# A change to a kernel

A Trainium2 kernel in raw Bass. Each change is traced through the code before it is run; then its result is given, and at the end why.

## The inputs

From the reference program:

~~~python
kernel_name = 'mk_seq_postln_d1_jaxref_r4_7253f3'
~~~

The reference program's inputs, by name, type and shape:

~~~text
L0_attn_x: float32 [8, 1024, 256]
L0_attn_Wq: float32 [256, 256]
L0_attn_bq: float32 [256]
L0_attn_Wk: float32 [256, 256]
L0_attn_bk: float32 [256]
L0_attn_Wv: float32 [256, 256]
L0_attn_bv: float32 [256]
L0_attn_Wo: float32 [256, 256]
L0_attn_bo: float32 [256]
L0_attn_ln_g: float32 [256]
L0_attn_ln_b: float32 [256]
L0_ffn_ln1_g: float32 [256]
L0_ffn_ln1_b: float32 [256]
L0_ffn_w1: float32 [1024, 256]
L0_ffn_b1: float32 [1024]
L0_ffn_ln2_g: float32 [1024]
L0_ffn_ln2_b: float32 [1024]
L0_ffn_w2: float32 [256, 1024]
L0_ffn_b2: float32 [256]
~~~

## The kernel

This version passes the check below. Parts that the changes do not touch are left out, as marked.

~~~python
from contextlib import ExitStack
import numpy as np
import concourse.bass as bass
from concourse import mybir
F32 = mybir.dt.float32
F32R = mybir.dt.float32r
ALU = mybir.AluOpType
ACT = mybir.ActivationFunctionType
AX_X = mybir.AxisListType.X
P = 128
EPS = 1e-5
ROUNDER = 1.5 * 2.0 ** 23
# ... lines 13 to 18 left out
NVEC = _at
SEEDED = (0, 1)
ATTEND_AT = (2, 3, 2, 0, 3, 2, 0, 3)
ROW = {"bq": 0, "bv": 1, "bo": 2, "b2": 3}
def wait_for(eng, semaphore, count):
    if not isinstance(count, int) or count > 0:
        eng.wait_ge(semaphore, count)
def both_halves(nc, x_tok, x_chan, wq, wk, wv, wo, w1, w2, vecs_d, rows_d, ident_d, mask_d, x1_scratch, out):
    NB, _, T, C = x_tok.shape
    N = T * P
    CH = C // P
    D = 16
    HEADS = C // D
    PAIRS = T // 2
# ... lines 33 to 38 stand in the diff
    TB = 4
    TOK = TB * P
    NK = NB * T // TB
# ... lines 42 to 51 left out
    with ExitStack() as ctx:
        def sb(name, shape, dt=F32):
            return ctx.enter_context(nc.sbuf_tensor(name, shape, dt))
        def sem(name):
            return ctx.enter_context(nc.semaphore(name))
        ring = ctx.enter_context(nc.psum_tensor("ring", [P, 4, 512], F32))
        ff_yps = ctx.enter_context(nc.psum_tensor("qps_sps_aps_then_y", [P, TB, 512], F32))
        qps, sps, aps = ff_yps[:, 0], ff_yps[:, 1], ff_yps[:, 2:4]
        vecs = sb("vecs", [P, NVEC])
        rows = sb("rows", [P, len(ROW), C])
# ... lines 62 to 67 left out
        xt = sb("xt", [P, 2, T, C])
# ... lines 69 to 72 left out
        w_hi, w_lo = sb("w_hi", [P, 2, CH, C], F32R), sb("w_lo", [P, 2, CH, C], F32R)
        wv_full, wo_full = sb("wv_full", [P, CH, C]), sb("wo_full", [P, CH, C])
# ... lines 75 to 79 left out
        bq_parts = sb("bq_parts", [P, 2, C], F32R)
        mask = sb("mask", [P, P])
        part = sb("part", [P, P], F32R)
        u_row = sb("u_row", [P, C])
        c_row = sb("c_row", [P, C])
# ... lines 85 to 109 left out
        eps = sb("eps", [P, T])
        rsZ = sb("rsZ", [P, T])
        nmr = sb("nmr", [P, T])
# ... lines 113 to 118 stand in the diff
                                                ("ff_flat", "ff_g_safe", "ff_g_all", "ff_g_inv", "ff_rho", "ff_sig"))
        ff_gain1 = sb("ff_gain1", [P, CH])
        ff_rs1 = sb("ff_rs1", [P, TB])
# ... lines 122 to 132 left out
        def dying(name, shape, dt=F32):
            return early.enter_context(nc.sbuf_tensor(name, shape, dt))
        w_raw = dying("w_raw", [P, 4, CH, C])
        xc = dying("xc", [P, CH, N])
        more = dying("more", [P, XB * TB * (C + 1) - 2 * CH * N])
        xc_hi, xc_lo, qw = [None] * 2, [None] * 2, [None] * 2
        xc_hi[0] = dying("xc_hi0", [P, CH, N], F32R)
        xc_lo[0] = dying("xc_lo0", [P, CH, N], F32R)
# ... lines 141 to 143 left out
        xc_hi[1] = dying("xc_hi1", [P, CH, N], F32R)
        xc_lo[1] = dying("xc_lo1", [P, CH, N], F32R)
        ek = dying("ek", [P, CH, N])
# ... lines 147 to 159 left out
        ff_yc = sb("ff_yc_over_xt_lo", [P, TB, C])
        ff_accp, ff_accd = sb("ff_accp_over_xt_lo", [P, TOK]), sb("ff_accd_over_xt_lo", [P, TOK])
        xt_in = [sem(f"xt_in{n}") for n in range(2)]
# ... lines 163 to 169 stand in the diff
        w_scaled = sem("w_scaled")
        w_high = [sem(f"w_high{n}") for n in range(4)]
        w_ready = [sem(f"w_ready{n}") for n in range(4)]
        bq_hi_ok, bq_ready = sem("bq_hi_ok"), sem("bq_ready")
# ... lines 174 to 178 left out
        rows_mm = sem("rows_mm")
        rows_ok = sem("rows_ok")
        xc_hi_ok, xc_lo_ok = sem("xc_hi_ok"), sem("xc_lo_ok")
        xt_hi_ok, xt_lo_ok, xt_c_ok = sem("xt_hi_ok"), sem("xt_lo_ok"), sem("xt_c_ok")
        k_mm, k_max, k_maxb, k_bias, k_exp = (sem(s) for s in ("k_mm", "k_max", "k_maxb", "k_bias", "k_exp"))
# ... lines 184 to 219 left out
        def q_bank(v):
            return aps[:, 1] if v % 2 == 0 else qps
# ... lines 222 to 227 left out
        f_raw = w_raw[:].rearrange("p n a c -> p (n a c)")
# ... lines 229 to 233 left out
        def ff_bank(k, m):
            return ring[:, (USES * k + FIRST_AT[m]) % RING]
        def ff_ht_bank(k, c):
            return ring[:, (USES * k + HT_AT[c]) % RING]
        def ff_sum_bank(k):
            return ring[:, (USES * k + SUM_AT) % RING]
# ... lines 240 to 258 stand in the diff
                    return
                wait_for(sp, z_ok, T * (b - 1))
                sp.dma_start(xt[:, b % 2], x_tok[b]).then_inc(xt_in[b % 2], 16)
            def store(b):
                if not 0 <= b < NB:
                    return
                for g in range(NG):
                    sp.wait_ge(x1_ok, T * b + GROUP * (g + 1))
                    sp.dma_start(x1_scratch[b, :, g * GROUP:(g + 1) * GROUP], z[:, g * GROUP:(g + 1) * GROUP]
                                 ).then_inc(x1_out, 16)
            def ff_load(k):
                sp.dma_start(ff_x1[:, k % XB], x1_scratch[k // 2, :, (k % 2) * TB:(k % 2 + 1) * TB]
                             ).then_inc(ff_x1_in[k % XB], 16)
            def ff_load_over(k):
                sp.wait_ge(ff_n_ok, TB * (k - XB + 1))
                sp.wait_ge(ff_x1c_ok, PIECES * (k - XB + 1))
                ff_load(k)
            def ff_store(k):
# ... lines 277 to 289 stand in the diff
                    sp.dma_start(f_raw, w2.rearrange("p a f -> p (a f)")).then_inc(f_in, 16)
                tok_load(b + 1)
                if b == 0:
                    sp.wait_ge(rows_mm, 1)
                    sp.dma_start(f_raw, w1.rearrange("p a f -> p (a f)")).then_inc(f_in, 16)
            sp.wait_ge(x1_out, 16 * NG * (NB - 2))
            sp.wait_ge(f_tern, 8)
            sp.wait_ge(xc_lo_ok, CH * NB)
            for k in range(XB):
                ff_load(k)
            store(NB - 2)
            ff_load_over(XB)
            store(NB - 1)
            sp.wait_ge(x1_out, 16 * NG * NB)
# ... lines 304 to 309 left out
            for g in range(2):
                sp.wait_ge(l_act, g + 2)
                if g == 1:
                    sp.wait_ge(l_dve, 1)
                sp.dma_start(out[NB - 1, :, T - TB + 2 * g:T - TB + 2 * g + 2], ff_z[:, (NK - 1) % 2, 2 * g:2 * g + 2]
                             ).then_inc(ff_o_out[(NK - 1) % 2], 16)
            sp.wait_ge(ff_o_out[0], 8 * NK)
            sp.wait_ge(ff_o_out[1], 8 * NK + 16)
        @block.gpsimd
        def _(pool):
            nc.gpsimd.memset(nhalf[:], -0.5).then_inc(half_ok, 1)
            for n, value in enumerate((ROUNDER + 1.0, 2.0, -1.0)):
                nc.gpsimd.memset(tern_bias[:, n:n + 1], value).then_inc(half_ok, 1)
            def chan_lo(b, c):
                if not 1 <= b < NB:
# ... lines 325 to 331 stand in the diff
                if not 0 <= b < NB:
                    return
                ts = slice(g * GROUP, (g + 1) * GROUP)
                pool.wait_ge(xt_hi_ok, b + 1)
                wait_for(pool, xe_mm, b)
                nc.gpsimd.tensor_tensor(xt_lo[:, ts], xt[:, b % 2, ts], xt_hi[:, ts].bitcast(F32), ALU.subtract
                                        ).then_inc(xt_lo_ok, 1)
                pool.wait_ge(xt_lo_ok, NG * b + g + 1)
            def tok_c(b, g):
                if not 0 <= b < NB:
                    return
                ts = slice(g * GROUP, (g + 1) * GROUP)
                pool.wait_ge(xt_lo_ok, NG * b + g + 1)
                if b == 0:
                    pool.wait_ge(rows_ok, 2)
                nc.gpsimd.tensor_tensor(xt[:, b % 2, ts], xt[:, b % 2, ts],
                                        c_row[:].rearrange("p (o c) -> p o c", o=1).to_broadcast([P, GROUP, C]),
                                        ALU.add).then_inc(xt_c_ok, 1)
                pool.wait_ge(xt_c_ok, NG * b + g + 1)
            def q_normalise(b, g):
                if not 0 <= b < NB:
                    return
                pool.wait_ge(q_inv, NG * b + g + 1)
                v = qw[b % 2][:, g * GROUP:(g + 1) * GROUP].rearrange("p t (h d) -> p (t h) d", d=D)
                nc.gpsimd.tensor_tensor(
                    v, v, qinv[:, g].rearrange("p (h o) -> p h o", o=1).to_broadcast([P, GROUP * HEADS, D]),
                    ALU.mult).then_inc(q_norm, 1)
                pool.wait_ge(q_norm, NG * b + g + 1)
            def attention_rstd(b, g):
# ... lines 361 to 364 left out
                nc.gpsimd.tensor_tensor(veA[:, gs], mvA[:, gs, 1], eps[:, gs], ALU.add).then_inc(a_eps, 1)
                pool.wait_ge(a_eps, NG * b + g + 1)
                nc.gpsimd.tensor_tensor(rsA[:, gs], veA[:, gs], nhalf[:, gs], ALU.pow).then_inc(a_rstd, 1)
            def norm_rstd(b, g):
# ... lines 369 to 375 left out
                nc.gpsimd.tensor_tensor(veZ[:, gs], vaZ[:, gs], eps[:, gs], ALU.add).then_inc(z_eps, 1)
# ... lines 377 to 391 left out
            def ff_norm_rstd(k):
# ... lines 393 to 396 left out
                nc.gpsimd.tensor_tensor(ff_rs1[:], ff_x1[:, k % XB, :, C], nhalf[:, 0:TB], ALU.pow).then_inc(ff_n_rstd, 1)
            def ff_hidden_rstd(k):
# ... lines 399 to 401 left out
                nc.gpsimd.tensor_tensor(ff_rsH[:], ff_var[:], nhalf[:, 0:TB], ALU.pow).then_inc(ff_r_rstd, 1)
            def ff_out_rstd(k):
# ... lines 404 to 407 left out
                nc.gpsimd.tensor_tensor(ff_rsZ[:], ff_veZ[:], nhalf[:, 0:TB], ALU.pow).then_inc(ff_z_rstd, 1)
            def ff_keep_residual(k, piece):
# ... lines 410 to 418 left out
                nc.gpsimd.tensor_tensor(ff_x1c[:, k % 2, ts], ff_x1[:, k % XB, ts, 0:C],
                                        ff_c_row[:].rearrange("p (o c) -> p o c", o=1).to_broadcast([P, n, C]),
                                        ALU.add).then_inc(ff_x1c_ok, 1)
            def ff_square_sum(k, m):
# ... lines 423 to 429 left out
                a = ff_sq[:, 0] if m == 1 else ff_accp[:]
                nc.gpsimd.tensor_tensor(ff_accp[:], a, ff_sq[:, m], ALU.add).then_inc(ff_sum_p, 1)
# ... lines 432 to 440 stand in the diff
                if b in (2, 5):
                    ternary_round(b // 5, 0)
                q_normalise(b, 1)
                chan_lo(b + 2, 0)
                tok_lo(b, 0)
                tok_lo(b, 1)
                attention_rstd(b - 1, 0)
                tok_c(b, 0)
                chan_lo(b + 2, 1)
                tok_c(b, 1)
# ... lines 451 to 506 left out
            for g in range(2):
                pool.wait_ge(l_eps, g + 1)
                nc.gpsimd.tensor_tensor(l_rs[:, 2 * g:2 * g + 2], l_ve[:, 2 * g:2 * g + 2], nhalf[:, 0:2], ALU.pow
                                        ).then_inc(l_rstd, 1)
        @block.scalar
        def _(act):
# ... lines 513 to 521 stand in the diff
                               ).then_inc(w_high[n], 1)
            def fold_wo():
                act.wait_ge(w_in[3], 16)
                act.wait_ge(v_in, 16)
                for c in range(CH):
                    nc.scalar.activation(lnb_wo[:, c], wo_full[:, c], ACT.Copy, scale=vec("ln_b", c)
                                         ).then_inc(w_scaled, 1)
                act.wait_ge(w_scaled, CH)
                for c in range(CH):
                    nc.scalar.activation(wo_full[:, c], wo_full[:, c], ACT.Copy, scale=vec("ln_g", c)
                                         ).then_inc(w_scaled, 1)
            def tok_hi(b):
                if not 0 <= b < NB:
                    return
                act.wait_ge(xt_in[b % 2], 16 * (b // 2 + 1))
                wait_for(act, xe_mm, b)
                nc.scalar.copy(xt_hi[:], xt[:, b % 2]).then_inc(xt_hi_ok, 1)
            def q_exponent(b, g):
                if not 0 <= b < NB:
                    return
                act.wait_ge(q_sub, PAIRS * b + 2 * (g + 1))
                v = qw[b % 2][:, g * GROUP:(g + 1) * GROUP]
                nc.scalar.activation(v, v, ACT.Exp).then_inc(q_exp, 1)
            def k_exponent(b, c):
# ... lines 546 to 551 stand in the diff
                                     ACT.Exp, bias=kbias[:, c:c + 1], accum_out=esum[:, c:c + 1]
                                     ).then_inc(k_exp, 1)
            def q_bias(b, v):
                if not 1 <= b < NB:
                    return
                act.wait_ge(q_sub, PAIRS * b + v - 1)
                if b == 1 and v == 0:
                    act.wait_ge(bq_in, 16)
                if v == 0:
                    wait_for(act, y_out, T * (b - 2))
                nc.scalar.copy(q_bank(v).rearrange("p (a c) -> p a c", c=C),
                               rows[:, ROW["bq"]].rearrange("p (o c) -> p o c", o=1).to_broadcast([P, 2, C])
                               ).then_inc(q_seed, 1)
            def state_copy(b):
# ... lines 566 to 568 left out
                nc.scalar.copy(xe[:].rearrange("p a c -> p (a c)"), sps).then_inc(xe_ok, 1)
            def product_out(b, t):
# ... lines 571 to 575 left out
                nc.scalar.copy(z[:, t, 0:C], a_bank(b, t)[:, P:P + C]).then_inc(y_out, 1)
            def state_out(b):
# ... lines 578 to 580 left out
                nc.scalar.copy(st[:].rearrange("p a c -> p (a c)"), sps[:, 0:C]).then_inc(st_ok, 1)
            def projected_high(b):
# ... lines 583 to 585 left out
                nc.scalar.copy(r_hi[:], r_f[:]).then_inc(r_hi_ok, 1)
            def pt_high(b, n):
                if not 0 <= b < NB:
                    return
                act.wait_ge(pt_tr, PAIRS * b + n + 1)
                g, c = n // CH, n % CH
                wait_for(act, ap_mm, T * (b - 1) + GROUP * (g + 1))
                nc.scalar.copy(pt_hi[:, c, g * 512:(g + 1) * 512], ring[:, n]).then_inc(pt_hi_ok, 1)
            def et_high(b, n):
                if not 0 <= b < NB:
                    return
                act.wait_ge(et_tr, PAIRS * b + n + 1)
                nc.scalar.copy(et_hi[:, 2 * n:2 * n + 2].rearrange("p t c -> p (t c)"), ring[:, n]
                               ).then_inc(et_hi_ok, 1)
# ... lines 600 to 652 left out
            def ff_square_and_high(k, m):
# ... lines 654 to 657 left out
                if n == 0:
                    act.wait_ge(pt_tr, PAIRS * NB)
                if n == FC // 2:
                    act.wait_ge(et_tr, PAIRS * NB)
# ... lines 662 to 667 left out
                nc.scalar.copy(ff_a_hi[:, m % DEPTH], ff_bank(k, m)).then_inc(ff_hi_ok, 1)
# ... lines 669 to 674 left out
            def ff_normalise_out(k, ts):
                if not 0 <= k < NK:
                    return
                act.wait_ge(ff_z_nmr, k + 1)
# ... lines 679 to 695 stand in the diff
                q_bias(b + 1, 1)
                squares(b - 2, 1)
                state_out(b - 1)
# ... lines 699 to 701 left out
                k_exponent(b, 0)
                chan_hi(b + 2)
                tok_hi(b)
                product_out(b - 1, 0)
                q_exponent(b + 1, 0)
# ... lines 707 to 868 left out
        def _(dve):
            nc.vector.memset(ones[:], 1.0).then_inc(consts, 1)
            nc.vector.memset(part[:].bitcast(F32), 2.0 / P).then_inc(consts, 1)
            def split_lo(out, full, hi):
                return nc.vector.tensor_tensor(out, full, hi.bitcast(F32), ALU.subtract)
            def weight_low(n):
                dve.wait_ge(w_high[n], 1)
                w = w_raw[:, n].rearrange("p a c -> p (a c)")
                hi, lo = (v[:, n].rearrange("p a c -> p (a c)") for v in (w_hi, w_lo))
                split_lo(lo, w, hi).then_inc(w_ready[n], 1)
            def split_vectors():
                dve.wait_ge(v_in, 16)
                nc.vector.tensor_copy(vparts[:, :, 0], vecs[:]).then_inc(v_hi_ok, 1)
                dve.wait_ge(v_hi_ok, 1)
                split_lo(vparts[:, :, 1], vecs[:], vparts[:, :, 0]).then_inc(v_ready, 1)
            def q_maximum(b, v):
                if not 0 <= b < NB:
                    return
                dve.wait_ge(q_mm, PAIRS * b + v + 1)
                nc.vector.tensor_reduce(qmx[:, v % 2], q_bank(v).rearrange("p (h d) -> p h d", d=D), AX_X, ALU.max
                                        ).then_inc(q_max, 1)
            def q_centre(b, v):
                if not 0 <= b < NB:
                    return
                dve.wait_ge(q_max, PAIRS * b + v + 1)
                nc.vector.tensor_tensor(
                    qw[b % 2][:, 2 * v:2 * v + 2].rearrange("p t (h d) -> p (t h) d", d=D),
                    q_bank(v).rearrange("p (h d) -> p h d", d=D),
                    qmx[:, v % 2].rearrange("p (h o) -> p h o", o=1).to_broadcast([P, 2 * HEADS, D]),
                    ALU.subtract).then_inc(q_sub, 1)
            def q_denominator(b, g):
                if not 0 <= b < NB:
                    return
                dve.wait_ge(q_exp, NG * b + g + 1)
                nc.vector.tensor_reduce(qsum[:, g], qw[b % 2][:, g * GROUP:(g + 1) * GROUP].rearrange(
                    "p t (h d) -> p (t h) d", d=D), AX_X, ALU.add).then_inc(q_sum, 1)
            def q_inverse(b, g):
                if not 0 <= b < NB:
                    return
                dve.wait_ge(q_sum, NG * b + g + 1)
                nc.vector.reciprocal(qinv[:, g], qsum[:, g]).then_inc(q_inv, 1)
# ... lines 910 to 936 left out
            def k_maximum(b, c):
                if not 0 <= b < NB:
                    return
                dve.wait_ge(k_mm, CH * b + c + 1)
                nc.vector.tensor_reduce(kmx[:, c:c + 1], ring[:, 2 * c:2 * c + 2].rearrange(
                    "p a n -> p (a n)"), AX_X, ALU.max).then_inc(k_max, 1)
                dve.wait_ge(k_max, CH * b + c + 1)
                nc.vector.tensor_tensor(kbm[:, c:c + 1], kmx[:, c:c + 1], vec("bk", c), ALU.add
                                        ).then_inc(k_maxb, 1)
                dve.wait_ge(k_maxb, CH * b + c + 1)
                nc.vector.tensor_tensor(kbias[:, c:c + 1], vec("bk", c), kbm[:, c:c + 1], ALU.subtract
                                        ).then_inc(k_bias, 1)
# ... lines 949 to 1015 left out
            def pt_low(b, n):
                if not 0 <= b < NB:
                    return
                dve.wait_ge(pt_hi_ok, PAIRS * b + n + 1)
                g, c = n // CH, n % CH
                seg = slice(g * 512, (g + 1) * 512)
                split_lo(pt_lo[:, c, seg], ring[:, n], pt_hi[:, c, seg]).then_inc(pt_lo_ok, 1)
            def et_low(b, n):
                if not 0 <= b < NB:
                    return
                dve.wait_ge(et_hi_ok, PAIRS * b + n + 1)
                split_lo(et_lo[:, 2 * n:2 * n + 2].rearrange("p t c -> p (t c)"), ring[:, n],
                         et_hi[:, 2 * n:2 * n + 2].rearrange("p t c -> p (t c)")).then_inc(et_lo_ok, 1)
            def ff_split_gain():
# ... lines 1030 to 1120 left out
            def ff_residual(k, ts):
                if not 0 <= k < NK:
                    return
                for t in ts:
                    dve.wait_ge(ff_x1c_ok, PIECES * k + t * PIECES // TB + 1)
                    nc.vector.scalar_tensor_tensor(
                        out=ff_z[:, k % 2, t], in0=ff_yc[:, t], scalar=ff_gain[:, t:t + 1], in1=ff_x1c[:, k % 2, t],
                        op0=ALU.mult, op1=ALU.add).then_inc(ff_z_ok, 1)
# ... lines 1129 to 1134 left out
            def ff_out_variance(k):
# ... lines 1136 to 1142 left out
                nc.vector.tensor_scalar(ff_veZ[:], ff_mvZ[:, :, 1], EPS, None, ALU.add).then_inc(ff_z_eps, 1)
            def last_variance(g):
# ... lines 1145 to 1150 left out
                nc.vector.tensor_scalar(l_ve[:, ts], l_mv[:, ts, 1], EPS, None, ALU.add).then_inc(l_eps, 1)
            def last_shift(g):
                ts = slice(2 * g, 2 * g + 2)
# ... lines 1154 to 1156 left out
            def ff_out_shift(k):
                if not 0 <= k < NK:
                    return
                dve.wait_ge(ff_z_rstd, k + 1)
# ... lines 1161 to 1195 stand in the diff
                state(b - 1)
                if b in (2, 5):
                    ternary_scales(b // 5)
                q_inverse(b, 0)
                q_maximum(b + 1, 0)
                k_maximum(b, 0)
                projected(b - 1)
                q_centre(b + 1, 0)
# ... lines 1204 to 1213 stand in the diff
                product_stats(b - 1, 0)
                q_centre(b + 1, 2)
                q_maximum(b + 1, 3)
                q_centre(b + 1, 3)
                product_stats(b - 1, 1)
                product_stats(b - 1, 2)
                q_denominator(b + 1, 0)
                product_stats(b - 1, 3)
                product_stats(b - 1, 4)
                pt_low(b, 0)
                out_variance(b - 1, 0)
                pt_low(b, 1)
                product_stats(b - 1, 5)
                product_stats(b - 1, 6)
                et_low(b, 0)
                et_low(b, 1)
                product_stats(b - 1, 7)
                pt_low(b, 2)
                pt_low(b, 3)
                q_denominator(b + 1, 1)
# ... lines 1234 to 1241 stand in the diff
            state(NB - 2)
            q_inverse(NB - 1, 0)
            k_maximum(NB - 1, 0)
# ... lines 1245 to 1247 left out
            k_maximum(NB - 1, 1)
            ff_sum_columns()
            q_inverse(NB - 1, 1)
# ... lines 1251 to 1373 left out
            nc.vector.tensor_scalar(ff_z[:, (NK - 1) % 2, 3], ff_z[:, (NK - 1) % 2, 3], l_rs[:, 3:4], l_shift[:, 3:4],
                                    ALU.mult, ALU.add).then_inc(l_dve, 1)
# ... lines 1376 to 1382 stand in the diff
                for dst, src in ((sps[:, 0:C], wo_full), (aps[:, 0, 0:C], lnb_wo[:])):
                    for c in range(CH):
                        last = nc.tensor.matmul(dst, ones[:], src[:, c], start=(c == 0), stop=(c == CH - 1))
                last.then_inc(rows_mm, 1)
            def weight_sums(n):
                pe.wait_ge(f_abs, 2 * n + 2)
                pe.wait_ge(y_out, T * (3 * n) + 7)
                for h in range(2):
                    last = nc.tensor.matmul(aps[:, 0, 0:1], ones[:], wabs[:, n, h:h + 1], start=(h == 0), stop=(h == 1))
                last.then_inc(f_sum, 1)
            def ternary_bias():
                pe.wait_ge(v_ready, 1)
                pe.wait_ge(f_tern, 4)
                pe.wait_ge(q_sub, PAIRS * NB)
                j = VEC["ln1_b"][0]
                for m in range(FC):
                    for c in range(CH):
                        last = nc.tensor.matmul(qps[:, 2 * m:2 * m + 2], t1[:, c, m * P:(m + 1) * P],
                                                vparts[:, j + c], start=(m == 0 and c == 0), stop=(c == CH - 1),
                                                skip_group_check=True)
                last.then_inc(f_bias, 1)
            def ternary_rows(first, last):
# ... lines 1405 to 1407 left out
                for n in range(first, last):
                    h, m = n // FC, n % FC
                    for piece in range(2):
                        j = VEC[("ln2_g", "ln2_b")[h]][0] + m
                        mm = nc.tensor.matmul(
                            qps[:, h * C:(h + 1) * C], vparts[:, j, piece:piece + 1].to_broadcast([P, P]),
                            t2[:, m], start=(n == 0 and piece == 0),
# ... lines 1415 to 1425 stand in the diff
                if b >= 1 and v in SEEDED:
# ... lines 1427 to 1442 stand in the diff
            pe.wait_ge(w_ready[1], 1)
            def k_product(b, m, h):
                if not 0 <= b < NB:
                    return
                pe.wait_ge(xc_lo_ok, CH * (b + 1))
                wait_for(pe, et_lo_ok, PAIRS * (b - 1) + 2 * m + h + 1)
                n = 0
                for c in range(CH):
                    ms, ns = slice(m * P, (m + 1) * P), slice(h * 512, (h + 1) * 512)
                    for w, a in split3(w_hi[:, 1, c, ms], w_lo[:, 1, c, ms],
                                       xc_hi[b % 2][:, c, ns], xc_lo[b % 2][:, c, ns]):
                        last = nc.tensor.matmul(ring[:, 2 * m + h], w, a, start=(n == 0), stop=(n == 5))
                        n += 1
                if h == 1:
                    last.then_inc(k_mm, 1)
            def state_product(b):
# ... lines 1459 to 1461 left out
                if b == 0:
                    pe.wait_ge(w_in[2], 16)
                for d in range(CH):
                    ds = slice(d * P, (d + 1) * P)
                    for a in range(CH):
                        last = nc.tensor.matmul(sps[:, d * C + d * P:d * C + (d + 1) * P], xe[:, a, ds],
                                                wv_full[:, a, ds], start=(d == 0 and a == 0), stop=(a == CH - 1),
                                                skip_group_check=True)
                last.then_inc(s_mm, 1)
            def state_transpose(b):
# ... lines 1472 to 1474 left out
                for c in range(CH):
                    s0, s1 = s_cols(c)
                    last = nc.tensor.transpose(sps[:, c * P:(c + 1) * P], r_f[:, c, s0:s1], ident[:])
                last.then_inc(st_tr, 1)
            def state_project(b):
# ... lines 1480 to 1482 left out
                for c in range(CH):
                    last = nc.tensor.matmul(sps[:, c * C:(c + 1) * C], st[:, c], wo_full[:, c], start=(c == 0), stop=True,
                                            skip_group_check=True)
                last.then_inc(m_mm, 1)
            def attend(b, t):
# ... lines 1488 to 1490 left out
                if t == 0:
                    pe.wait_ge(r_lo_ok, b + 1)
                    if b == 0:
                        pe.wait_ge(rows_ok, 2)
                    if b in (1, 4):
                        pe.wait_ge(f_mean, b // 4 + 1)
                if t % GROUP == 0:
                    pe.wait_ge(pt_lo_ok, PAIRS * b + CH * (g + 1))
                if t in (1, 3) and b + 2 < NB:
                    pe.wait_ge(q_sub, PAIRS * (b + 2) + (3 if t == 1 else 4))
# ... lines 1501 to 1503 left out
                for c in range(CH):
                    out = a_bank(b, t)[:, c * P:c * P + RW]
                    for k, (l, r) in enumerate(split3(pt_hi[:, c, ts], pt_lo[:, c, ts],
                                                      r_hi[:, c], r_lo[:, c])):
                        last = nc.tensor.matmul(out, l, r, start=(c == 0 and k == 0),
                                                stop=(c == CH - 1 and k == 2), skip_group_check=True)
                last.then_inc(ap_mm, 1)
            def state_sum(b, n):
                if not 0 <= b < NB:
                    return
                pe.wait_ge(et_lo_ok, PAIRS * b + n + 1)
                if n % 2 == 0:
                    pe.wait_ge(xt_lo_ok, NG * b + n // 2 + 1)
                if n == 0:
                    wait_for(pe, m_cent, CH * b)
                for t in (2 * n, 2 * n + 1):
                    for a in range(CH):
                        as_ = slice(a * P, (a + 1) * P)
                        for k, (x, e) in enumerate(split3(xt_hi[:, t, as_], xt_lo[:, t, as_],
                                                          et_hi[:, t], et_lo[:, t])):
                            last = nc.tensor.matmul(
                                sps[:, a * C:(a + 1) * C], x, e, start=(t == 0 and a == 0 and k == 0),
                                stop=(t == T - 1 and k == 2), skip_group_check=True)
                if n == PAIRS - 1:
                    last.then_inc(xe_mm, 1)
            def q_transposes(b, n):
                if not 0 <= b < NB:
                    return
                g, c = n // CH, n % CH
                if b == 0 and n == 0:
                    pe.wait_ge(m_in, 32)
                pe.wait_ge(k_exp, CH * b + n // 2 + 1)
                pe.wait_ge(q_norm, NG * b + g + 1)
                for j in range(GROUP):
                    last = nc.tensor.transpose(ring[:, n, j * P:(j + 1) * P],
                                               qw[b % 2][:, g * GROUP + j, c * P:(c + 1) * P], ident[:])
                last.then_inc(pt_tr, 1)
            def e_transposes(b, n):
                if not 0 <= b < NB:
                    return
                pe.wait_ge(pt_lo_ok, PAIRS * b + n + 1)
                pe.wait_ge(k_exp, CH * (b + 1))
                for h in range(2):
                    for c in range(CH):
                        t = 2 * n + h
                        last = nc.tensor.transpose(ring[:, n, h * C + c * P:h * C + (c + 1) * P],
                                                   ek[:, c, t * P:(t + 1) * P], ident[:])
                last.then_inc(et_tr, 1)
# ... lines 1552 to 1554 left out
            def ff_transposes(k, c):
# ... lines 1556 to 1558 left out
                if k == 0 and c == 0:
                    pe.wait_ge(et_lo_ok, PAIRS * (NB - 1) + 1)
                if k == 0 and c == 1:
                    pe.wait_ge(et_lo_ok, PAIRS * (NB - 1) + 3)
                if k == 1 and c == 0:
                    pe.wait_ge(et_lo_ok, PAIRS * (NB - 1) + 4)
# ... lines 1565 to 1570 left out
                for t in range(TB):
                    last = nc.tensor.transpose(ff_ht_bank(k, c)[:, t * P:(t + 1) * P], ff_xn[:, t, c * P:(c + 1) * P],
                                               ident[:])
                last.then_inc(ff_ht_tr, 1)
            def ff_sum_transposes(k):
# ... lines 1576 to 1582 left out
                for t in range(TB):
                    last = nc.tensor.transpose(ff_sum_bank(k)[:, t * P:(t + 1) * P], ff_accd[:, t * P:(t + 1) * P],
                                               ident[:])
                last.then_inc(ff_r_tr, 1)
            def ff_first(k, m):
# ... lines 1588 to 1623 left out
                if k == 0 and m == 0:
                    pe.wait_ge(et_lo_ok, PAIRS * (NB - 1) + 2)
# ... lines 1626 to 1630 left out
            def ff_second(k, m):
# ... lines 1632 to 1638 left out
                for t in range(TB):
                    if m == 0:
                        wait_for(pe, ff_yc_ok, TB * (k - 1) + t + 1)
                    if k == 0 and m == 0:
                        if t == 0:
                            pe.wait_ge(q_sub, PAIRS * NB)
# ... lines 1645 to 1647 left out
                        else:
                            pe.wait_ge(y_out, T * NB - 3 + t)
                    for j, a in enumerate((ff_a_hi, ff_a_lo)):
# ... lines 1651 to 1657 stand in the diff
                state_product(b - 1)
                k_product(b, 0, 1)
                q_product(b + 1, 0)
                state_transpose(b - 1)
                k_product(b, 1, 0)
# ... lines 1663 to 1670 stand in the diff
                q_transposes(b, 1)
                q_product(b + 1, 3)
                attend(b - 1, 1)
# ... lines 1674 to 1677 left out
                q_transposes(b, 2)
                e_transposes(b, 0)
                attend(b - 1, 6)
                e_transposes(b, 1)
# ... lines 1682 to 1776 left out
def program(nc, a, out):
    NB, _, T, C = a["x_tok"].shape
# ... lines 1779 to 1782 left out
def kernel(**inputs):
# ... lines 1784 to 1787 left out
    B, N, C = x.shape
    T = N // P
    x_tok = x.reshape(B, P, T, C)
# ... lines 1791 to 1817 left out
~~~

## The check

Each version is built for the chip and then run in the instruction-level simulator with its race detector on. The run must end, and the outputs must be finite and agree with the reference within bounds. A version can fail by a data race, a semaphore race, a deadlock, NaN or inf, wrong values, a read of memory that it has not written, or a refusal by the build. The simulator fills memory that was never written with NaN and refuses most reads of bytes that still belong to an earlier tile.

## Change 1, to the kernel above

~~~diff
--- before.py
+++ after.py
@@ -33,6 +33,8 @@
     GROUP = 4
     NG = T // GROUP
     HALF = N // 2
+    FIRST = ((0, N // 4), (N // 4, N // 2), (N // 2, N))
+    SPARKS = 20
     F = w1.shape[2]
     FC = F // P
     RW = C + P
@@ -113,6 +115,7 @@
         nhalf = sb("nhalf", [P, T])
         fence = sb("fence", [P, 1])
         tern_bias = sb("tern_bias", [P, 3])
+        spark = sb("spark", [P, 1])
         ff_xn = sb("ff_xn", [P, TB, C])
         ff_g_hi = sb("ff_g_hi", [P, FC], F32R)
         ff_flat, ff_g_safe, ff_g_all, ff_g_inv, ff_rho, ff_sig = (sb(n, [P, FC]) for n in
@@ -163,7 +166,8 @@
         xc_in = sem("xc_in")
         bq_in, rows_in = sem("bq_in"), sem("rows_in")
         first_in = [sem(f"first_in{h}") for h in range(2)]
-        first_hi_ok = sem("first_hi_ok")
+        first_hi_ok, first_lo_ok = sem("first_hi_ok"), sem("first_lo_ok")
+        second_in = sem("second_in")
         w_in = [sem(f"w_in{n}") for n in range(4)]
         v_in, m_in = sem("v_in"), sem("m_in")
         consts, half_ok = sem("consts"), sem("half_ok")
@@ -240,19 +244,19 @@
         block = ctx.enter_context(nc.Block())
         @block.sync
         def _(sp):
-            sp.dma_start(w_raw[:, 0], wq).then_inc(w_in[0], 16)
+            def first_load(h):
+                half = slice(h * HALF, (h + 1) * HALF)
+                sp.dma_start(xc[:, :, half], x_chan[0][:, :, half]).then_inc(first_in[h], 16)
+            first_load(0)
             sp.dma_start(rows[:, 0], rows_d[:, 0]).then_inc(bq_in, 16)
-            for h in range(2):
-                sp.dma_start(xc[:, :, h * HALF:(h + 1) * HALF], x_chan[0][:, :, h * HALF:(h + 1) * HALF]
-                             ).then_inc(first_in[h], 16)
-            sp.dma_start(w_raw[:, 1], wk).then_inc(w_in[1], 16)
-            sp.dma_start(vecs[:], vecs_d).then_inc(v_in, 16)
-            sp.dma_start(wv_full[:], wv).then_inc(w_in[2], 16)
+            first_load(1)
+            sp.dma_start(ek[:], x_chan[1]).then_inc(second_in, 16)
             sp.dma_start(wo_full[:], wo).then_inc(w_in[3], 16)
+            sp.dma_start(xt[:, 0], x_tok[0]).then_inc(xt_in[0], 16)
             def chan_load(b):
-                if not 0 <= b < NB:
-                    return
-                sp.wait_ge(xc_lo_ok, CH * b)
+                if not 2 <= b < NB:
+                    return
+                sp.wait_ge(xc_lo_ok, CH if b == 2 else CH * b)
                 sp.dma_start(xc[:], x_chan[b]).then_inc(xc_in, 16)
             def tok_load(b):
                 if not 0 <= b < NB:
@@ -277,13 +281,14 @@
                 dst = out[k // 2, :, (k % 2) * TB:(k % 2 + 1) * TB]
                 sp.wait_ge(ff_o_ok, TB * (k + 1))
                 sp.dma_start(dst, ff_z[:, k % 2]).then_inc(ff_o_out[k % 2], 16)
-            chan_load(1)
-            sp.dma_start(xt[:, 0], x_tok[0]).then_inc(xt_in[0], 16)
+            chan_load(2)
+            sp.dma_start(wv_full[:], wv).then_inc(w_in[2], 16)
             sp.dma_start(ident[:], ident_d).then_inc(m_in, 16)
             sp.dma_start(mask[:], mask_d).then_inc(m_in, 16)
             sp.dma_start(rows[:, 1:], rows_d[:, 1:]).then_inc(rows_in, 16)
             for b in range(NB):
-                chan_load(b + 2)
+                if b >= 1:
+                    chan_load(b + 2)
                 store(b - 2)
                 if b == 4:
                     sp.wait_ge(f_tern, 4)
@@ -325,7 +330,8 @@
                     return
                 pool.wait_ge(xc_hi_ok, b)
                 wait_for(pool, k_mm, CH * (b - 1))
-                nc.gpsimd.tensor_tensor(xc_lo[b % 2][:, c], xc[:, c], xc_hi[b % 2][:, c].bitcast(F32), ALU.subtract
+                raw = ek if b == 1 else xc
+                nc.gpsimd.tensor_tensor(xc_lo[b % 2][:, c], raw[:, c], xc_hi[b % 2][:, c].bitcast(F32), ALU.subtract
                                         ).then_inc(xc_lo_ok, 1)
                 pool.wait_ge(xc_lo_ok, CH * b + c + 1)
             def tok_lo(b, g):
@@ -432,9 +438,29 @@
             nc.gpsimd.memset(inv_c[:], 1.0 / C).then_inc(half_ok, 1)
             nc.gpsimd.memset(eps[:], EPS).then_inc(half_ok, 1)
             pool.wait_ge(half_ok, 6)
+            pool.wait_ge(bq_in, 16)
+            for h in range(2):
+                nc.gpsimd.tensor_copy(bq_parts[:, h], rows[:, ROW["bq"]]).then_inc(bq_hi_ok, 1)
+            pool.wait_ge(bq_hi_ok, 2)
+            for h in range(2):
+                nc.gpsimd.tensor_tensor(bq_parts[P // 2:, h], rows[P // 2:, ROW["bq"]],
+                                        bq_parts[P // 2:, h].bitcast(F32), ALU.subtract).then_inc(bq_ready, 1)
+                pool.wait_ge(bq_ready, h + 1)
+            pool.wait_ge(w_high[1], 1)
+            nc.gpsimd.tensor_tensor(w_lo[:, 1], w_raw[:, 1], w_hi[:, 1].bitcast(F32), ALU.subtract
+                                    ).then_inc(w_ready[1], 1)
+            pool.wait_ge(w_ready[1], 1)
             chan_lo(1, 0)
             chan_lo(1, 1)
-            for b in range(NB - 1):
+            q_normalise(0, 0)
+            tok_lo(0, 0)
+            q_normalise(0, 1)
+            tok_lo(0, 1)
+            chan_lo(2, 0)
+            chan_lo(2, 1)
+            tok_c(0, 0)
+            tok_c(0, 1)
+            for b in range(1, NB - 1):
                 norm_rstd(b - 2, 0)
                 norm_rstd(b - 2, 1)
                 q_normalise(b, 0)
@@ -513,9 +539,12 @@
             def chan_hi(b):
                 if not 1 <= b < NB:
                     return
-                act.wait_ge(xc_in, 16 * b)
-                wait_for(act, k_mm, CH * (b - 1))
-                nc.scalar.copy(xc_hi[b % 2][:], xc[:]).then_inc(xc_hi_ok, 1)
+                if b == 1:
+                    act.wait_ge(second_in, 16)
+                else:
+                    act.wait_ge(xc_in, 16 * (b - 1))
+                    act.wait_ge(k_mm, CH * (b - 1))
+                nc.scalar.copy(xc_hi[b % 2][:], ek[:] if b == 1 else xc[:]).then_inc(xc_hi_ok, 1)
             def weight_high(n):
                 act.wait_ge(w_in[n], 16)
                 nc.scalar.copy(w_hi[:, n].rearrange("p a c -> p (a c)"), w_raw[:, n].rearrange("p a c -> p (a c)")
@@ -546,6 +575,8 @@
                 if not 0 <= b < NB:
                     return
                 act.wait_ge(k_bias, CH * b + c + 1)
+                if b == 0:
+                    act.wait_ge(xc_lo_ok, CH + c + 1)
                 wait_for(act, et_tr, PAIRS * b)
                 wait_for(act, e_inv, CH * b)
                 nc.scalar.activation(ek[:, c], ring[:, 2 * c:2 * c + 2].rearrange("p a n -> p (a n)"),
@@ -679,17 +710,36 @@
                 for t in ts:
                     nc.scalar.activation(ff_z[:, k % 2, t], ff_z[:, k % 2, t], ACT.Identity, bias=ff_nmr[:, t:t + 1],
                                          scale=ff_rsZ[:, t:t + 1]).then_inc(ff_o_ok, 1)
+            act.dma_start(vecs[:], vecs_d).then_inc(v_in, 16)
+            act.dma_start(w_raw[:, 0], wq).then_inc(w_in[0], 16)
+            act.dma_start(w_raw[:, 1], wk).then_inc(w_in[1], 16)
             act.wait_ge(half_ok, 6)
-            for h in range(2):
-                half = slice(h * HALF, (h + 1) * HALF)
-                act.wait_ge(first_in[h], 16)
-                nc.scalar.copy(xc_hi[0][:, :, half], xc[:, :, half]).then_inc(first_hi_ok, 1)
+            nc.scalar.activation(spark[:], nhalf[:, 0:1], ACT.Exp)
+            for n, (t0, t1_) in enumerate(FIRST):
+                act.wait_ge(first_in[n // 2], 16)
+                nc.scalar.copy(xc_hi[0][:, :, t0:t1_], xc[:, :, t0:t1_]).then_inc(first_hi_ok, 1)
             weight_high(1)
-            fold_wo()
             chan_hi(1)
             q_exponent(0, 0)
+            fold_wo()
+            q_bias(1, 0)
             q_exponent(0, 1)
-            for b in range(NB - 1):
+            q_bias(1, 1)
+            tok_hi(0)
+            k_exponent(0, 0)
+            chan_hi(2)
+            k_exponent(0, 1)
+            pt_high(0, 0)
+            pt_high(0, 1)
+            q_exponent(1, 0)
+            et_high(0, 0)
+            et_high(0, 1)
+            pt_high(0, 2)
+            pt_high(0, 3)
+            et_high(0, 2)
+            et_high(0, 3)
+            q_exponent(1, 1)
+            for b in range(1, NB - 1):
                 q_bias(b + 1, 0)
                 state_copy(b - 1)
                 squares(b - 2, 0)
@@ -1161,35 +1211,50 @@
                 wait_for(dve, ff_o_ok, TB * k)
                 nc.vector.scalar_tensor_tensor(out=ff_nmr[:], in0=ff_mvZ[:, :, 0], scalar=-1.0, in1=ff_rsZ[:],
                                                op0=ALU.mult, op1=ALU.mult).then_inc(ff_z_nmr, 1)
+            def folded_rows_out():
+                dve.wait_ge(rows_mm, 1)
+                nc.vector.tensor_copy(u_row[:], sps[:, 0:C]).then_inc(rows_ok, 1)
+                nc.vector.tensor_tensor(c_row[:], aps[:, 0, 0:C], rows[:, ROW["bo"]], ALU.add).then_inc(rows_ok, 1)
+            split_vectors()
+            ff_split_gain()
             dve.wait_ge(w_in[0], 16)
             nc.vector.tensor_copy(w_hi[:, 0].rearrange("p a c -> p (a c)"), w_raw[:, 0].rearrange("p a c -> p (a c)")
                                   ).then_inc(w_high[0], 1)
             weight_low(0)
-            dve.wait_ge(bq_in, 16)
-            for h in range(2):
-                nc.vector.tensor_copy(bq_parts[:, h], rows[:, ROW["bq"]]).then_inc(bq_hi_ok, 1)
-            dve.wait_ge(bq_hi_ok, 2)
-            for h in range(2):
-                split_lo(bq_parts[P // 2:, h], rows[P // 2:, ROW["bq"]], bq_parts[P // 2:, h]).then_inc(bq_ready, 1)
-            for h in range(2):
-                half = slice(h * HALF, (h + 1) * HALF)
-                dve.wait_ge(first_hi_ok, h + 1)
-                split_lo(xc_lo[0][:, :, half], xc[:, :, half], xc_hi[0][:, :, half]).then_inc(xc_lo_ok, 1)
-            weight_low(1)
-            for v in range(2):
+            for n, (t0, t1_) in enumerate(FIRST):
+                dve.wait_ge(first_hi_ok, n + 1)
+                split_lo(xc_lo[0][:, :, t0:t1_], xc[:, :, t0:t1_], xc_hi[0][:, :, t0:t1_]
+                         ).then_inc(first_lo_ok if n == 0 else xc_lo_ok, 1)
+            for v in range(PAIRS):
                 q_maximum(0, v)
                 q_centre(0, v)
-            split_vectors()
-            q_maximum(0, 2)
-            q_centre(0, 2)
             q_denominator(0, 0)
-            q_maximum(0, 3)
-            q_centre(0, 3)
-            def folded_rows_out():
-                dve.wait_ge(rows_mm, 1)
-                nc.vector.tensor_copy(u_row[:], sps[:, 0:C]).then_inc(rows_ok, 1)
-                nc.vector.tensor_tensor(c_row[:], aps[:, 0, 0:C], rows[:, ROW["bo"]], ALU.add).then_inc(rows_ok, 1)
-            for b in range(NB - 1):
+            q_inverse(0, 0)
+            k_maximum(0, 0)
+            q_denominator(0, 1)
+            q_inverse(0, 1)
+            k_maximum(0, 1)
+            q_maximum(1, 0)
+            q_centre(1, 0)
+            q_maximum(1, 1)
+            pt_low(0, 0)
+            pt_low(0, 1)
+            q_centre(1, 1)
+            et_low(0, 0)
+            et_low(0, 1)
+            pt_low(0, 2)
+            pt_low(0, 3)
+            q_maximum(1, 2)
+            q_centre(1, 2)
+            et_low(0, 2)
+            et_low(0, 3)
+            dve.wait_ge(rows_in, 16)
+            folded_rows_out()
+            q_maximum(1, 3)
+            q_centre(1, 3)
+            q_denominator(1, 0)
+            q_denominator(1, 1)
+            for b in range(1, NB - 1):
                 residual(b - 2, 0)
                 residual(b - 2, 1)
                 e_inverse(b - 1)
@@ -1204,10 +1269,6 @@
                 q_maximum(b + 1, 1)
                 projected_low(b - 1)
                 k_maximum(b, 1)
-                if b == 0:
-                    q_denominator(0, 1)
-                    dve.wait_ge(rows_in, 16)
-                    folded_rows_out()
                 q_inverse(b, 1)
                 q_centre(b + 1, 1)
                 q_maximum(b + 1, 2)
@@ -1234,8 +1295,6 @@
                 et_low(b, 2)
                 et_low(b, 3)
                 out_variance(b - 1, 1)
-                if b == 0:
-                    ff_split_gain()
             residual(NB - 3, 0)
             residual(NB - 3, 1)
             e_inverse(NB - 2)
@@ -1376,7 +1435,8 @@
         @block.tensor
         def _(pe):
             pe.wait_ge(consts, 2)
-            pe.wait_ge(bq_ready, 2)
+            for n in range(SPARKS):
+                nc.tensor.matmul(ring[:, 0, 0:P], part[:], part[:], start=True, stop=True)
             pe.wait_ge(w_ready[0], 1)
             def folded_wo_rows():
                 pe.wait_ge(w_scaled, 2 * CH)
@@ -1415,11 +1475,17 @@
                             stop=(m == FC - 1 and piece == 1), skip_group_check=True)
                 if last == 2 * FC:
                     mm.then_inc(f_rows, 1)
+            def q_bias_row(v, start):
+                return nc.tensor.matmul(q_bank(v), part[:], bq_parts[:].rearrange("p a c -> p (a c)"), start=start,
+                                        stop=not start, skip_group_check=True)
             def q_product(b, v):
                 if not 0 <= b < NB:
                     return
                 if b == 0:
-                    pe.wait_ge(xc_lo_ok, 1 + v // 2)
+                    if v == 0:
+                        pe.wait_ge(first_lo_ok, 1)
+                    else:
+                        pe.wait_ge(xc_lo_ok, 1 + v // 2)
                 elif v == 0:
                     pe.wait_ge(xc_lo_ok, CH * (b + 1))
                     wait_for(pe, y_out, T * (b - 2))
@@ -1427,16 +1493,21 @@
                     pe.wait_ge(q_seed, len(SEEDED) * (b - 1) + v + 1)
                 else:
                     wait_for(pe, q_sub, PAIRS * b + v - 1)
-                    nc.tensor.matmul(q_bank(v), part[:], bq_parts[:].rearrange("p a c -> p (a c)"), start=True,
-                                     stop=False, skip_group_check=True)
+                    if b >= 1:
+                        q_bias_row(v, True)
                 for h in range(2):
                     ts = slice((2 * v + h) * P, (2 * v + h + 1) * P)
                     out = q_bank(v)[:, h * C:(h + 1) * C]
                     for c in range(CH):
                         for k, (a, w) in enumerate(split3(xc_hi[b % 2][:, c, ts], xc_lo[b % 2][:, c, ts],
                                                           w_hi[:, 0, c], w_lo[:, 0, c])):
-                            last = nc.tensor.matmul(out, a, w, start=False, stop=(c == CH - 1 and k == 2),
+                            last = nc.tensor.matmul(out, a, w, start=(b == 0 and h == 0 and c == 0 and k == 0),
+                                                    stop=(b >= 1 and c == CH - 1 and k == 2),
                                                     skip_group_check=True)
+                if b == 0:
+                    if v == 0:
+                        pe.wait_ge(bq_ready, 2)
+                    last = q_bias_row(v, False)
                 last.then_inc(q_mm, 1)
             for v in range(PAIRS):
                 q_product(0, v)
@@ -1651,7 +1722,28 @@
                         last = nc.tensor.matmul(ff_yps[:, t, 0:C + 2], a[:, m % DEPTH, t * P:(t + 1) * P], ff_w2[:, m],
                                                 start=(m == 0 and j == 0), stop=(m == FC - 1 and j == 1))
                 last.then_inc(ff_y_mm, 1)
-            for b in range(NB - 1):
+            k_product(0, 0, 0)
+            k_product(0, 0, 1)
+            k_product(0, 1, 0)
+            k_product(0, 1, 1)
+            q_product(1, 0)
+            q_product(1, 1)
+            q_transposes(0, 0)
+            q_transposes(0, 1)
+            folded_wo_rows()
+            q_product(1, 2)
+            e_transposes(0, 0)
+            e_transposes(0, 1)
+            q_transposes(0, 2)
+            q_transposes(0, 3)
+            q_product(1, 3)
+            state_sum(0, 0)
+            e_transposes(0, 2)
+            e_transposes(0, 3)
+            state_sum(0, 1)
+            state_sum(0, 2)
+            state_sum(0, 3)
+            for b in range(1, NB - 1):
                 if b in (2, 5):
                     weight_sums(b // 5)
                 k_product(b, 0, 0)
@@ -1663,8 +1755,6 @@
                 state_project(b - 1)
                 q_product(b + 1, 1)
                 k_product(b, 1, 1)
-                if b == 0:
-                    folded_wo_rows()
                 q_product(b + 1, 2)
                 attend(b - 1, 0)
                 q_transposes(b, 0)
~~~

### Trace

1. Hunks in order.
 - Constants: `FIRST` (three token ranges) and `SPARKS = 20`.
 - `spark` [P,1] added.
 - Semaphores `first_lo_ok` and `second_in` added.
 - SP prologue: `x_chan[1]` is loaded into `ek` on `second_in`. The loads of `vecs`, wq and wk leave SP. `chan_load` starts at batch 2 with `xc_lo_ok` at CH.
 - SP later: `chan_load(2)` and `wv_full` come ahead of the loop.
 - Pool `chan_lo`: reads `ek` when b is 1.
 - Pool prologue: `bq_parts`, `w_lo[:, 1]`, and batch 0 unrolled.
 - ACT `chan_hi`: `second_in` or `xc_in`. `k_exponent(0, c)` gains a wait on `xc_lo_ok`.
 - ACT prologue: three DMA issues, the spark Exp, three `FIRST` copies, batch 0 unrolled.
 - DVE: `FIRST` lows, batch 0 unrolled, `folded_rows_out` moved behind `et_low(0, 3)`; `ff_split_gain` moved early.
 - PE: sparks into ring bank 0, batch 0 bias placed last, batch 0 unrolled with `folded_wo_rows` before `q_product(1, 2)`.

2. Spark operands. PE waits `consts` 2, which covers `part`, and writes `ring[:, 0, 0:P]`. `k_product(0, 0, 0)` later writes that bank from the same engine with start set, and nobody reads in between. `spark` reads `nhalf` after `half_ok` 6 (nhalf, three tern columns, inv_c, eps make six). Its output is never read. Closed.

3. Bias last, batch 0. Does h = 1 lose or keep stale data? The one start matmul is h=0, c=0, k=0. The Trainium skill (PSUM) says it clears the bits of the whole bank over the written quadrants. The output has P rows, so all quadrants are cleared. The first h=1 matmul therefore overwrites, later ones add, and `q_bias_row(v, False)` adds over all 512 columns. `pe.wait_ge(bq_ready, 2)` stands before v = 0's bias. For v = 2 the bank `aps[:, 1]` is reused after `q_sub` 1, and for v = 3 `qps` after `q_sub` 2. Closed.

4. Pool `bq_parts`. The copy waits `bq_in`, the subtraction waits `bq_hi_ok` 2, and `bq_ready` reaches 2. All operands are SBUF, and partitions 64 to 127 match on every operand. `w_lo[:, 1]` waits `w_high[1]`, which follows `w_in[1]`, and PE still waits `w_ready[1]`. Closed.

5. `ek` as staging. The writer is the DMA on `second_in`. The readers are `chan_hi(1)` and the two `chan_lo(1, c)`. The overwriter is `k_exponent(0, c)`, behind `act.wait_ge(xc_lo_ok, CH + c + 1)`, that is 3 and 4. ACT's own `chan_hi(1)` precedes it, and Pool waits on it through `xc_hi_ok`. At 4 all increments of the first two batches must have landed; at 3 the meaning depends on which engine posted which. That leads to the counts of `xc_lo_ok`.

6. Counts of `xc_lo_ok`. DVE posts n=0 on `first_lo_ok`, and n=1 and n=2 on `xc_lo_ok`, making 2 = CH. Pool posts `chan_lo(1, 0)` and `(1, 1)` to make 4. The total fits CH per batch. Is Pool's third increment ordered after DVE's second?

7. Pool's path to it: `pool.wait_ge(half_ok, 6)`, `bq_in` (DMA), its own `bq_hi_ok` and `bq_ready`, then `w_high[1]` from ACT, its own `w_ready[1]`, then `pool.wait_ge(xc_hi_ok, b)` with b = 1. `k_mm` at count 0 is skipped.
 ACT's path to `xc_hi_ok` 1: `half_ok`, `first_in[0]`, `first_in[1]`, `w_in[1]`, `second_in`.
 SP issues `second_in` with no wait in front.
 No link in the chain touches a DVE semaphore.

8. Before the change the same increments were ordered: `chan_load(1)` did `sp.wait_ge(xc_lo_ok, CH * b)` = 2, then the DMA raised `xc_in`, then ACT and Pool followed. The new `second_in` path drops that edge. DVE now has `split_vectors`, `ff_split_gain`, the wait for `w_in[0]` and `weight_low(0)` ahead of its lows, so no order against Pool can be inferred.

9. Consequence on the waits. `q_product(0, 1)` does `pe.wait_ge(xc_lo_ok, 1 + v // 2)` = 1. That 1 can come from DVE n=1 or Pool's `chan_lo(1, 0)`. In the second case PE reads `xc_lo[0]` tokens 256 to 511 with nothing ordering DVE's write. `q_product(0, 2)` waits 2 with the same ambiguity. `chan_load(2)` waits CH = 2 and may overwrite `xc` while DVE still reads its half. Finding: waits on `xc_lo_ok` that different, mutually unordered increments can meet.

10. `folded_rows_out` in its new place. PE's `folded_wo_rows` writes `sps[:, 0:C]`. DVE reads it with `tensor_copy(u_row[:], sps[:, 0:C])` after `et_low(0, 3)`. PE runs `state_sum(0, 0)` after `q_product(1, 3)`. Does it wait for that read? Its waits are `et_lo_ok` 1 and `xt_lo_ok` 1, with `m_cent` at 0 skipped. `q_product(1, 3)` asks `q_sub` 6, that is `q_centre(1, 1)`. All of these precede the DVE read.

11. The order is in fact the wrong way round. `et_low(0, 2)` needs `et_tr` 3 from `e_transposes(0, 2)`, which PE issues after `state_sum(0, 0)`. Batch 0's state sum therefore starts with start set on `sps` before `u_row` is taken, on every schedule. `state_sum(0, 1)`, with `et_lo_ok` 2, and the later ones are unordered against the DVE read of the same bank. Before the change `folded_rows_out` stood ahead of `et_low(0, 0)`, so `et_lo_ok` gated it. Second finding: a wrong `u_row`, plus a PSUM access race, later in the run.

12. Deadlock check. Pool `tok_c(0, 0)` waits `rows_ok` 2, which DVE posts after `et_low(0, 3)`. That chain needs `tok_lo(0, 0)` and both `q_normalise(0, g)`, all earlier on Pool. Pool's `chan_lo(2, c)` needs `xc_hi_ok` 2, hence `xc_in` 16 and `k_mm` 2, and PE's four k products are early. No cycle is visible.

13. Remaining counts. `xc_in` is 16*(b-1) for b from 2, matching loads that start at batch 2. `xt[:, 0]` still raises `xt_in[0]` once. `wo_full` and `vecs` are awaited by `fold_wo` through `w_in[3]` and `v_in`. `rows_in` is awaited before `folded_rows_out`. These close.

14. Weighing. Two faults stand. The `xc_lo_ok` one is met first: it concerns the second batch-0 Q product, well before any state sum, and it is structural because no edge orders the DVE and Pool increments. The `sps` overwrite is certain in effect, but lies later in the run; it would appear as a data race or wrong values if the semaphore fault were not reported. The forecast is a semaphore race on `xc_lo_ok`.

Verdict before the run: it fails with a semaphore race (chance of passing: 3 in 100).

### Result

The version failed with a semaphore race.

~~~text
SemaphoreRace: Pool (I-225) increments semaphore 147:xc_lo_ok from 2 to 3 and is not ordered after PE (I-5451)'s wait for it >= 1, which can be met by DVE (I-3137) (incremented it to 1) and also by this update: on hardware the wait may pass after either.
~~~

## Trying a fix

Steps 6 to 9 found it: Pool (I-225), a `chan_lo(1, c)` subtraction, raises `xc_lo_ok` from 2 to 3, unordered against DVE (I-3137)'s count 1 and the wait for 1 of PE (I-5451), `q_product(0, 1)`. Steps 10 and 11 name a second fault, on `sps`, mended too.

~~~diff
--- before.py
+++ after.py
@@ -451,4 +451,5 @@
                                     ).then_inc(w_ready[1], 1)
             pool.wait_ge(w_ready[1], 1)
+            pool.wait_ge(xc_lo_ok, CH)
             chan_lo(1, 0)
             chan_lo(1, 1)
@@ -1241,4 +1242,6 @@
             pt_low(0, 1)
             q_centre(1, 1)
+            dve.wait_ge(rows_in, 16)
+            folded_rows_out()
             et_low(0, 0)
             et_low(0, 1)
@@ -1249,6 +1252,4 @@
             et_low(0, 2)
             et_low(0, 3)
-            dve.wait_ge(rows_in, 16)
-            folded_rows_out()
             q_maximum(1, 3)
             q_centre(1, 3)
~~~

Pool's increments now follow both DVE increments, which the waits for 1 and 2 count. DVE's lows need nothing from Pool, so no cycle arises. With the row reads before `et_low(0, 0)`, `et_lo_ok` 1 holds `state_sum(0, 0)` back; `rows_mm` needs no `et_low`, so that wait can be met. The risk lies in left-out lines, such as those of `ff_split_gain`, and in a further fault hidden so far. Chance of passing: 82 in 100.

The patched version passed the check.

The run confirms both edits together, in the simulator and not on a chip; neither was tested alone. Waiting for CH cures the shared count, and the moved row reads leave `sps` free in time. The wait gives up overlap of Pool's batch 1 lows with DVE's batch 0 lows; a separate semaphore for DVE would keep it. "DVE's lows need nothing from Pool" is false: ACT's `act.wait_ge(half_ok, 6)` precedes `first_hi_ok`; those increments come earlier on Pool, so no cycle follows.

## Why change 1 failed

A later increment is safe if it is ordered after the wait, or after the increments that the wait counted; before the repair, Pool's first had neither order. The old `sp.wait_ge(xc_lo_ok, CH * b)` in `chan_load(1)` supplied the second kind, through SP's DMA and ACT.

For `sps`, a reader must be done before any later matmul changes its data, with start set or without; `et_lo_ok` gives that order only when the reads precede `et_low(0, 0)`.

On a chip the first fault could do harm: the Trainium skill says engines synchronise only through semaphores, and no other orders this read. Whether timing would expose it is not run.

The trace in hindsight. The forecast was right, by the reported cause; steps 7 to 9 decided it.

Step 5 is false in "at 3 the meaning depends on which engine posted which". After its first increment Pool does `pool.wait_ge(xc_lo_ok, CH * b + c + 1)`, which is 3, so it cannot post a second until both DVE increments are in. A count of 3 is always two from DVE and one from Pool; only 1 and 2 are ambiguous. For the same reason step 14's "no edge orders the DVE and Pool increments" is too wide: it holds for Pool's first increment alone.

The second fault, steps 10 and 11, follows from printed lines, but no message showed it. The patched version mends both together, so its pass does not prove the second one separately. The pass also settles step 12's deadlock doubt for the patched version.

To carry over. When a load is moved to a new buffer and semaphore so that it starts earlier, check whether the old load's wait was what ordered two engines' increments of one shared semaphore. If it was, restore that order with a wait or give each engine its own count.
